# A change to a kernel

A Trainium2 kernel in Tile for eight cores. Each change is traced through the code before it is run; then its result is given, and at the end why.

## The inputs

From the reference program:

~~~python
kernel_name = 'mk_sandwich_d1_jaxref_r8_04eed4'
_drawn_inputs = setup_float32
def setup_float32(seed: int=0):
    np.random.seed(seed)
    _w = jnp.asarray
    def _L0_attn_setup():
        import jax, jax.numpy as jnp
        import numpy as np
        D_MODEL = 128
        NUM_HEADS = 16
        D_K = D_MODEL // NUM_HEADS
        B, S = (4, 256)
        key = jax.random.key(0)
        k1, k2, k3 = jax.random.split(key, 3)
        x = jax.random.normal(k1, (B, S, D_MODEL), dtype=jnp.float32)
        w_qkv = jax.random.normal(k2, (3, NUM_HEADS, D_K, D_MODEL), dtype=jnp.float32) / np.sqrt(D_MODEL)
        w_o = jax.random.normal(k3, (D_MODEL, D_MODEL), dtype=jnp.float32) / np.sqrt(D_MODEL)
        return {'x': x, 'w_qkv': w_qkv, 'w_o': w_o}
    _L0_attn_in = _L0_attn_setup()
    def _L0_ffn_setup():
        import jax, jax.numpy as jnp
        import numpy as np
        D_MODEL = 128
        DEPTH = 8
        M = 2 ** DEPTH
        N_INTERNAL = M - 1
        B, T = (8, 512)
        def _leaf_probs(gate):
            BT = gate.shape[0]
            lp = jnp.ones((BT, M), dtype=gate.dtype)
            for level in range(DEPTH):
                n = 2 ** level
                half = M // (2 * n)
                g = gate[:, n - 1:2 * n - 1]
                f = jnp.stack([1.0 - g, g], axis=-1)
                f = jnp.broadcast_to(f[..., None], (BT, n, 2, half))
                lp = lp * f.reshape(BT, M)
            return lp
        key = jax.random.key(0)
        ks = jax.random.split(key, 7)
        x = jax.random.normal(ks[0], (B, T, D_MODEL), dtype=jnp.float32)
        Wq = jax.random.normal(ks[1], (D_MODEL, D_MODEL), dtype=jnp.float32) * 0.02
        routers = jax.random.normal(ks[2], (N_INTERNAL, D_MODEL), dtype=jnp.float32) * 0.02
        leaf_keys = jax.random.normal(ks[3], (M, D_MODEL), dtype=jnp.float32) * 0.02
        leaf_values = jax.random.normal(ks[4], (M, D_MODEL), dtype=jnp.float32) * 0.02
        Wout_w = jax.random.normal(ks[5], (D_MODEL, D_MODEL), dtype=jnp.float32) * 0.02
        Wout_b = jax.random.normal(ks[6], (D_MODEL,), dtype=jnp.float32) * 0.02
        return {'x': x, 'Wq': Wq, 'routers': routers, 'leaf_keys': leaf_keys, 'leaf_values': leaf_values, 'Wout_w': Wout_w, 'Wout_b': Wout_b}
    _L0_ffn_in = _L0_ffn_setup()
    _d = {'L0_attn_x': _L0_attn_in['x'], 'L0_attn_w_qkv': _L0_attn_in['w_qkv'], 'L0_attn_w_o': _L0_attn_in['w_o'], 'L0_ffn_Wq': _L0_ffn_in['Wq'], 'L0_ffn_routers': _L0_ffn_in['routers'], 'L0_ffn_leaf_keys': _L0_ffn_in['leaf_keys'], 'L0_ffn_leaf_values': _L0_ffn_in['leaf_values'], 'L0_ffn_Wout_w': _L0_ffn_in['Wout_w'], 'L0_ffn_Wout_b': _L0_ffn_in['Wout_b']}
    _x0 = _d['L0_attn_x']
    _d['L0_attn_x'] = jax.random.normal(jax.random.fold_in(jax.random.key(0), 1), (32, 256, 128), dtype=_x0.dtype)
    del _x0
    return _d
def setup_float32(seed=0):
    import zlib
    import numpy as np
    out = dict(_drawn_inputs(seed))
    spreads = {}
    factors = {'L0_ffn_Wq': 8.0,
     'L0_ffn_routers': 8.0,
     'L0_ffn_leaf_values': 7.314,
     'L0_ffn_Wout_w': 7.051}
    for name, (base, spread) in spreads.items():
        noise = np.random.default_rng([zlib.crc32(name.encode()), seed]).standard_normal(out[name].shape)
        drawn = base * np.exp(spread * noise) if base else spread * noise
        out[name] = jnp.asarray(drawn.astype(out[name].dtype))
    for name, factor in factors.items():
        out[name] = (out[name] * factor).astype(out[name].dtype)
    return out
def setup_inputs():
    return {k: jnp.asarray(v).astype(jnp.bfloat16) for k, v in setup_float32(0).items()}
~~~

## The kernel

This version passes the check below. Parts that the changes do not touch are left out, as marked.

~~~python
import numpy as np
from concourse import mybir, bass
from concourse.libnrt import PhysicalAddress, get_dma_mask_from_physical, logical_to_physical_core_id
F32 = mybir.dt.float32
BF = mybir.dt.bfloat16
ALU = mybir.AluOpType
ACT = mybir.ActivationFunctionType
NS = 4
NWARM = 38
PR = {"a": [12.6, 15.88, 16.92, 17.05, 17.22], "b0": [21.46, -7.58, 18.42, 45.75], "b1": [-49.49, 16.31, 40.1, 73.46],
      "n": [-21.18, 12.58, 30.92, 10.53, -5.48], "c": [-15.84, 11.18, 14.03, 45.74, 14.0],
      "pp": 10.49, "gp": 16.94, "grel": 5404, "prel": 7515, "wrel": 40000, "nw": 24, "slack": 60, "pm": [168, 24, 162, 212]}
I32 = mybir.dt.int32
VERBOSE = True
def input_shard_spec():
    return {"L0_attn_x": (("core_a", "core_b", "hbm"), None, None)}
def _bitrev(v, k):
    r = 0
    for i in range(k):
        r |= ((v >> i) & 1) << (k - 1 - i)
    return r
def _tables():
    pr = np.zeros((256, 256), np.float32)
    for k in range(8):
        n = 1 << k
        for j in range(n):
            pr[n - 1 + _bitrev(j, k), n + j] = 1.0
    pl = np.zeros((256, 256), np.float32)
    for c in range(128):
        a = _bitrev(c, 8)
# ... lines 31 to 38 left out
    pl = pl.reshape(2, 128, 256).transpose(1, 0, 2).reshape(128, 512)
    return m8, np.ascontiguousarray(np.concatenate([pr, pl], 1))
LAT = {"pe": 200, "act": 165, "dve": 140, "pool": 75, "sp": 0}
class Slot:
    def __init__(self, sched, pool, tag, shape, dt):
        self.sched, self.pool, self.tag, self.shape, self.dt = sched, pool, tag, shape, dt
        self.t = None
        self.release = None
    def get(self):
        if self.t is None:
            self.t = self.pool.tile(self.shape, self.dt, name=self.tag)
        return self.t
class Sched:
    def __init__(self, caps):
        self.ops = []
        self.pen = {}
        self.caps = caps
    def op(self, eng, dur, fn, deps=(), prio=0, alloc=None, free=()):
        if not isinstance(eng, dict):
            f = fn
            eng, fn = {eng: dur}, lambda e: f()
        self.ops.append([eng, None, fn, [d for d in deps if d is not None], prio, alloc, list(free), None])
        return len(self.ops) - 1
    def order(self, t0=0, slack=40):
        ops = self.ops
        n = len(ops)
        end = [None] * n
        succ = [[] for _ in range(n)]
        need = [0] * n
        for i, o in enumerate(ops):
            need[i] = len(o[3])
            for d in o[3]:
                succ[d].append(i)
        cand = {}
        def add(i):
            for e in ops[i][0]:
                r = t0
                for d in ops[i][3]:
                    de = ops[d][7]
                    r = max(r, end[d] + (0 if de == e == "pe" or ops[d][1] == 0 else LAT.get(de, 0)))
                cand.setdefault(e, {})[i] = r
        for i in range(n):
# ... lines 81 to 141 left out
        self.end = end
        return sched
    def emit(self, **kw):
        sched = self.order(**kw)
        for _, i in sched:
            self.ops[i][2](self.ops[i][7])
        return sched
def kernel(tc, ins, outs):
    nc = tc.nc
    out = outs[0]
    x = ins["L0_attn_x"]
    EPS = 1e-5
    ISQ = 1.0 / np.sqrt(8.0)
    V, P, A, T, G = nc.vector, nc.tensor, nc.scalar, nc.tensor, nc.gpsimd
    with tc.sbuf_pool(name="const", bufs=1) as cp, \
            tc.sbuf_pool(name="pp", bufs=16) as ppool, \
            tc.psum_pool(name="sc", bufs=3) as psc, \
            tc.psum_pool(name="po", bufs=1) as pso, \
            tc.psum_pool(name="pa", bufs=1) as psa, \
            tc.psum_pool(name="pm", bufs=1) as psm:
        S = Sched({"sc": 3, "O": 1, "m": 1, "c0": 1, "c1": 1, "c2": 1, "pt": 16})
        direct = []
        def op(eng, dur, fn, deps=(), prio=0, alloc=None, free=()):
            if direct:
                fn(next(iter(eng))) if isinstance(eng, dict) else fn()
                return None
            return S.op(eng, dur, fn, deps, prio, alloc, free)
        def slot(tag, shape, dt):
            pool = {"sc": psc, "O": pso, "m": psa, "pt": ppool}.get(tag, psm)
            return Slot(S, pool, tag, shape, dt)
        def tile(shape, dt, name):
            return cp.tile(shape, dt, name="f" + name if direct else name)
# ... lines 174 to 176 left out
        ptab = nc.inline_tensor(pnp)
        xts = [tile([128, 2, 128], BF, f"x{s}") for s in range(NS)]
        m8 = tile([128, 8], F32, "m8")
        wqkv = tile([128, 3, 128], BF, "wqkv")
# ... lines 181 to 187 left out
        def dma(eng, o, i, deps=(), prio=0):
            q = {"sp": nc.sync, "actq": nc.scalar, "poolq": nc.gpsimd}[eng]
            return op({"sp": "sp", "actq": "act", "poolq": "pool"}[eng], 600, lambda: q.dma_start(out=o, in_=i), deps, prio)
        def load(eng, o, i, deps=(), prio=0):
            d = dma(eng, o, i, deps, prio)
            k = "dl%d" % len(S.ops)
            return op(k, {"sp": 1750, "actq": 2300, "poolq": 3200}[eng], lambda: None, [d])
        xv = lambda s: x[s].rearrange("(b p) m -> p b m", p=128)
        ld_x = [None] * NS
        ld_x[0] = load("sp", xts[0][:], xv(0), prio=-10)
        ld_m8 = load("actq", m8[:], m8tab[:], prio=-10)
        ld_wqkv = load("sp", wqkv[:], ins["L0_attn_w_qkv"].rearrange("c h k m -> (h k) c m"), prio=-9)
        ld_x[1] = load("sp", xts[1][:], xv(1), prio=-8)
        z_rt = op("dve", 140, lambda: V.memset(rt[:], 0.0), prio=-10)
        ld_wo = load("sp", wo[:], ins["L0_attn_w_o"][:, :], prio=-7)
        ld_wq = load("sp", wq[:], ins["L0_ffn_Wq"][:, :], prio=-6)
        ld_rt0 = load("sp", rt[:, 0, :], ins["L0_ffn_routers"][0:128, :], [z_rt], prio=-6)
        ld_rt1 = load("sp", rt[0:127, 1, :], ins["L0_ffn_routers"][128:255, :], [z_rt], prio=-6)
        ld_x[2] = load("sp", xts[2][:], xv(2), prio=-5)
        ld_lv = load("sp", lv[:], ins["L0_ffn_leaf_values"].rearrange("(c p) d -> p c d", p=128), prio=-4)
        ld_wout = load("sp", wout[:], ins["L0_ffn_Wout_w"][:, :], prio=-3)
        ld_bb = load("sp", bb[:], ins["L0_ffn_Wout_b"].rearrange("(p o) -> p o", o=1), prio=-2)
        ld_x[3] = load("sp", xts[3][:], xv(3), prio=-1)
        ident_t = tile([128, 128], BF, "ident")
        ident = ident_t[:]
        mhalf = tile([128, 2], F32, "mhalf")
        mneg = tile([128, 4, 128], BF, "mneg")
        cen_t = tile([128, 128], BF, "cen")
        cen = cen_t[:]
        mask = tile([128, 8, 128], BF, "mask")
        mask4 = mask[:].rearrange("p (a b) n -> p a b n", a=2)
        wz = tile([128, 512], BF, "wz")
        def mk_ident():
            G.memset(ident, 0.0)
            G.affine_select(out=ident, in_=ident, pattern=[[1, 128]], compare_op=ALU.not_equal,
                            fill=1.0, base=0, channel_multiplier=-1)
        c_ident = op("pool", 500, mk_ident, prio=-10)
        c_mhalf = op("pool", 50, lambda: G.memset(mhalf[:], -0.5), prio=-10)
        ld_perm = load("poolq", perm[:], ptab[:], [c_mhalf], prio=2)
        pr = perm[:, 0:512].rearrange("p (c n) -> p c n", c=2)
        pl = perm[:, 512:1024].rearrange("p (c n) -> p c n", c=2)
        def mk_mneg():
            V.memset(mneg[:], 0.0)
        c_mn0 = op("dve", 140, mk_mneg, prio=-9)
        c_mneg = op("pool", 600, lambda: G.affine_select(
            out=mneg[:], in_=mneg[:], pattern=[[0, 4], [1, 128]], compare_op=ALU.is_ge,
            fill=-30000.0, base=0, channel_multiplier=-1), [c_mn0], prio=-9)
        c_cen = op("dve", 102, lambda: V.tensor_scalar(out=cen, in0=ident, scalar1=-1.0 / 128, scalar2=None, op0=ALU.add),
                   [c_ident], prio=1)
        m8b = m8[:].rearrange("p (a o) -> p a o", o=1)
        c_mask = op("act", 960, lambda: A.copy(out=mask[:], in_=m8b.to_broadcast([128, 8, 128])), [ld_m8], prio=-5)
        c_wz = op("dve", 140, lambda: V.memset(wz[:], 0.0), prio=-20)
        vaug = [tile([128, 2, 16, 9], BF, f"vaug{k}") for k in range(NS)]
        c_va = [op("dve", 80, lambda k=k: V.memset(vaug[k][:].rearrange("p b h k -> p (b h) k")[:, :, 8:9], 1.0), prio=-9 + k)
                for k in range(NS)]
        def warm(deps=()):
            sl = slot("sc", [128, 4, 128], F32)
            def f():
                t = sl.get()
                T.matmul(t[:, 0, :], lhsT=wz[:, 0:128], rhs=wz[:, 0:128], start=True, stop=True)
            return op("pe", 107, f, [c_wz, *deps], prio=90, alloc=sl, free=[sl])
        for _ in range(NWARM):
            warm()
        def evac(n, dst, src, deps, prio, free=(), psbf=False, engs=("dve", "act"), scale=None):
            cost = {"dve": 65 + n / (1.92 if psbf else .96), "act": 52 + n / 1.2}
            def f(e):
                if e == "dve" and scale is None:
                    V.tensor_copy(out=dst(), in_=src())
                elif e == "dve":
                    V.tensor_scalar(out=dst(), in0=src(), scalar1=scale, scalar2=None, op0=ALU.mult)
                elif scale is None:
                    A.copy(out=dst(), in_=src())
                else:
                    A.mul(out=dst(), in_=src(), mul=scale)
            return op({k: cost[k] for k in engs}, 0, f, deps, prio, free=free)
        wT = tile([128, 3, 128], BF, "wT")
        def stage(name, n, mms, deps, prio, scale=None, tag="c0", dt=F32):
            sl = slot(tag, [128, n], F32)
            t = tile([128, n], BF, name)
            def f():
                ps = sl.get()
                for k, (lhsT, rhs) in enumerate(mms):
                    T.matmul(ps[:], lhsT=lhsT, rhs=rhs, start=k == 0, stop=k == len(mms) - 1)
            a = op("pe", n / 2 * len(mms), f, deps, prio, alloc=sl)
            return t, evac(n, lambda: t[:], lambda: sl.get()[:], [a], prio, [sl], scale=scale)
        w_sl = slot("c0", [128, 3, 128], BF)
        def f():
            ps = w_sl.get()
            for c in range(3):
                T.transpose(ps[:, c, :], wqkv[:, c, :], ident)
        a = op("pe", 200, f, [ld_wqkv, c_ident], -2, alloc=w_sl)
        r_wT = evac(384, lambda: wT[:], lambda: w_sl.get()[:], [a], -2, [w_sl], True)
        PP = PR["pp"]
        p_rel = op("rel_p", PR["prel"], lambda: None)
        woTC, r_wo = stage("woTC", 128, [(wo[:], cen)], [ld_wo, c_cen, p_rel], PP)
        rtp, r1 = stage("rtp", 256, [(rt[:, c, :], pr[:, c, :]) for c in range(2)], [ld_rt0, ld_rt1, ld_perm, p_rel], PP)
        g0, r2 = stage("g0", 256, [(wq[:], rtp[:])], [r1, ld_wq], PP)
        GT, r_GT = stage("GT", 256, [(cen, g0[:])], [r2, c_cen], PP, 0.5)
        lvt, r3 = stage("lvt", 256, [(lv[:, c, :], pl[:, c, :]) for c in range(2)], [ld_lv, ld_perm, p_rel], PP, tag="c1")
        woc, r4 = stage("woc", 128, [(wout[:], cen)], [ld_wout, c_cen, p_rel], PP, tag="c2")
        bbc = bb[:].to_broadcast([128, 128])
        LV2 = []
        r_LV = []
        for c in range(2):
            t, r = stage(f"LV2{c}", 128, [(lvt[:, c * 128:(c + 1) * 128], woc[:])] + [(bbc, cen)] * (c == 0), [r3, r4, ld_bb], PP, tag="c1")
            LV2.append(t)
            r_LV.append(r)
        def stats(src, nt, name, deps, prio, free=()):
            mv = tile([128, nt, 2], F32, name)
            st = tile([128, nt, 6], F32, name + "s")
            r = []
            for b in range(nt):
                a = op("dve", 202, lambda b=b: V.bn_stats(out=st[:, b, :], in_=src()[:, b, :]), deps, prio)
                r.append(op("dve", 75, lambda b=b: V.bn_aggr(out=mv[:, b, :], in_=st[:, b, :]), [a], prio))
            return mv, r
        sqe = tile([128, 1], F32, "sqe")
        c_sqe = op("pool", 50, lambda: G.memset(sqe[:], float((EPS / 128) ** 0.5)), prio=-9)
        def var0(src, nt, name, deps, prio):
            mv = tile([128, nt, 2], F32, name)
            st = tile([128, nt, 6], F32, name + "s")
            jk = tile([128, nt, 128], BF, name + "j")
            got = {}
            r = []
            def f(e, b):
                if e == "act":
                    A.activation(out=jk[:, b, :], in_=src()[:, b, :], func=ACT.Square, scale=float(128 ** -.5),
                                 bias=sqe[:, 0:1], accum_out=mv[:, b, 1:2])
                else:
                    V.bn_stats(out=st[:, b, :], in_=src()[:, b, :])
                    got[b] = True
            def g(b):
                if b in got:
                    V.bn_aggr(out=mv[:, b, :], in_=st[:, b, :])
            def h(b):
                if b in got:
                    V.tensor_scalar(out=mv[:, b, 1:2], in0=mv[:, b, 1:2], scalar1=EPS, scalar2=None, op0=ALU.add)
            for b in range(nt):
                a = op({"dve": 200, "act": 345}, 0, lambda e, b=b: f(e, b), deps + [c_sqe], prio)
                if not direct:
                    S.pen[a] = {"dve": 480}
                c = op({"dve": lambda a=a: 75 if S.ops[a][7] == "dve" else 0}, 0, lambda e, b=b: g(b), [a], prio)
                r.append(op({"dve": lambda a=a: 70 if S.ops[a][7] == "dve" else 0}, 0, lambda e, b=b: h(b), [c], prio))
            return mv, r
        epst = tile([128, 2], F32, "epst")
        c_eps = op("pool", 50, lambda: G.memset(epst[:], EPS), prio=-9)
        def rstd_of(mv, nt, name, deps, prio, add=True):
            r = tile([128, nt], F32, name)
            if not add:
                return r, op("pool", 345 + 160 * nt, lambda: G.tensor_tensor(
                    out=r[:], in0=mv[:, :, 1], in1=mhalf[:, 0:nt], op=ALU.pow), deps + [c_mhalf], prio)
            t = tile([128, nt], F32, name + "e")
            def f(e):
                if e == "dve":
                    V.tensor_scalar(out=t[:], in0=mv[:, :, 1], scalar1=EPS, scalar2=None, op0=ALU.add)
                else:
                    G.tensor_tensor(out=t[:], in0=mv[:, :, 1], in1=epst[:, 0:nt], op=ALU.add)
            a = op({"dve": 70, "pool": 145}, 0, f, deps + [c_eps], prio)
            b = op("pool", 345 + 160 * nt, lambda: G.tensor_tensor(out=r[:], in0=t[:], in1=mhalf[:, 0:nt], op=ALU.pow),
                   [a, c_mhalf], prio)
            return r, b
        qvs = [tile([128, 2, 4, 256], BF, f"qv{s}") for s in range(NS)]
        vep = [tile([128, 2], F32, f"vep{s}") for s in range(NS)]
        ve1, r_ve1, r_qv, r_va = {}, {}, {}, {}
        def stage_a(s, bs, prio):
            nt = len(bs)
            xt = xts[s][:, bs[0]:bs[-1] + 1, :]
            sl = slice(bs[0] * 128, bs[-1] * 128 + 128)
            sfx = f"_{s}_{bs[0]}"
            mv, r = stats(lambda: xt, nt, "mv1" + sfx, [ld_x[s]], prio)
            rs, a_rs = rstd_of(mv, nt, "rs1" + sfx, r, prio)
            a_vp = op("dve", 70, lambda: V.tensor_scalar(out=vep[s][:, bs[0]:bs[-1] + 1], in0=mv[:, :, 1], scalar1=1.0 + EPS,
                                                         scalar2=None, op0=ALU.add), r, prio + 3)
            nm = tile([128, nt], F32, "nm" + sfx)
            a_nm = op("dve", 70, lambda: V.tensor_scalar(out=nm[:], in0=mv[:, :, 0], scalar1=-1.0, scalar2=None, op0=ALU.mult), r, prio + .01)
            xs = tile([128, nt, 128], BF, "xs" + sfx)
            r = []
            for b in range(nt):
                r_ve1[(s, bs[b])] = a_vp
                r.append(op({"dve": 223, "pool": 421}, 0, lambda e, b=b: (V if e == "dve" else G).tensor_scalar(
                    out=xs[:, b, :], in0=xt[:, b, :], scalar1=nm[:, b:b + 1],
                    scalar2=rs[:, b:b + 1], op0=ALU.add, op1=ALU.mult), [a_rs, a_nm], prio))
            p1 = slot("m", [128, nt * 128], BF)
            def f():
                ps = p1.get()
                for b in range(nt):
                    T.transpose(ps[:, b * 128:(b + 1) * 128], xs[:, b, :], ident)
            a = op("pe", 65 * nt, f, r + [c_ident], prio, alloc=p1)
            xT = tile([128, nt * 128], BF, "xT" + sfx)
            a = evac(128 * nt, lambda: xT[:], lambda: p1.get()[:], [a], prio, [p1], True)
            p2 = slot("m", [128, 2, nt * 128], F32)
            def f():
                ps = p2.get()
                for c in range(2):
                    T.matmul(ps[:, c, :], lhsT=wT[:, c, :], rhs=xT[:], start=True, stop=True)
            b = op("pe", 110 * nt, f, [a, r_wT], prio, alloc=p2)
            qk = tile([128, 2, nt * 128], BF, "qk" + sfx)
            b = evac(256 * nt, lambda: qk[:], lambda: p2.get()[:], [b], prio, [p2])
            qv = qvs[s]
            def msk(q):
                V.tensor_tensor(
                    out=qv[:, q, :, sl].rearrange("p j (b n) -> p j b n", n=128),
                    in0=qk[:, q].rearrange("p (b n) -> p b n", n=128).unsqueeze(1).to_broadcast([128, 4, nt, 128]),
                    in1=mask4[:, q].unsqueeze(2).to_broadcast([128, 4, nt, 128]), op=ALU.mult)
            rr = [op("dve", 70 + 267 * nt, lambda: msk(0), [b, c_mask], prio)]
            if nt == 1:
                rr.append(op("dve", 70 + 267 * nt, lambda: msk(1), [b, c_mask], prio))
            else:
                for k in range(4):
                    rr.append(op({"dve": 196, "pool": 445}, 0, lambda e, k=k: (V if e == "dve" else G).tensor_scalar(
                        out=qv[:, 1, k, sl], in0=qk[:, 1], scalar1=m8[:, 4 + k:5 + k], scalar2=1.0,
                        op0=ALU.mult, op1=ALU.mult), [b, ld_m8], prio + .1 * k))
            for k in bs:
                r_qv[(s, k)] = rr
            p3 = slot("m", [128, nt, 128], F32)
            def f():
                ps = p3.get()
                for b in range(nt):
                    T.matmul(ps[:, b, :], lhsT=xT[:, b * 128:(b + 1) * 128], rhs=wT[:, 2, :], start=True, stop=True)
            b = op("pe", 60 * nt, f, [a, r_wT], prio + .5, alloc=p3)
            b = evac(128 * nt, lambda: vaug[s][:, bs[0]:bs[-1] + 1, :, 0:8],
                     lambda: p3.get()[:].rearrange("p b (h k) -> p b h k", h=16), [b, c_va[s]], prio + .5, [p3])
            for k in bs:
                r_va[(s, k)] = b
        def unit(s, i, tb, sb, pemask, prio):
            qv = qvs[s]
            sl = slot("sc", [128, 4, 128], F32)
            pt = slot("pt", [128, 4, 128], BF)
            pm = tb == sb and pemask
            def f():
                ps = sl.get()
                T.matmul(ps[:], lhsT=qv[:, 1, i, tb * 128:(tb + 1) * 128],
                         rhs=qv[:, 0, :, sb * 128:(sb + 1) * 128], start=True, stop=not pm)
                if pm:
                    T.matmul(ps[:], lhsT=ident, rhs=mneg[:], start=False, stop=True)
            a = op("pe", 230 * (1 + pm), f, r_qv[(s, tb)] + r_qv[(s, sb)] + [c_mneg if pm else None], prio, alloc=sl)
            def g():
                A.activation(out=pt.get()[:], in_=sl.get()[:], func=ACT.Exp, scale=ISQ)
            a = op("act", 478, g, [a], prio, alloc=pt, free=[sl])
            if tb == sb and not pemask:
                a = op("pool", 579, lambda: G.affine_select(
                    out=pt.get()[:], in_=pt.get()[:], pattern=[[0, 4], [1, 128]],
                    compare_op=ALU.is_ge, fill=0.0, base=0, channel_multiplier=-1), [a], prio)
            return pt, a
        def pv(s, i, b, O, srcs, prio, first, dO):
            va = vaug[s]
            n = len(srcs)
            def f():
                o = O.get()
                for j in range(4):
                    h = 4 * i + j
                    for k, (pt, tb, _) in enumerate(srcs):
                        T.matmul(o[:, b, h, :], lhsT=pt.get()[:, j, :], rhs=va[:, tb, h, :], start=k == 0, stop=k == n - 1)
            return op("pe", 30 * 4 * n, f, [r for _, _, r in srcs] + [r_va[(s, tb)] for _, tb, _ in srcs] + dO, prio + .2,
                      alloc=O if first else None, free=[pt for pt, _, _ in srcs])
        def tile0(s, O, prio, b=0):
            r = []
            for i in range(4):
                p, a = unit(s, i, 0, 0, bool(PR["pm"][s] >> i & 1), prio + .01 * i)
                r.append(pv(s, i, b, O, [(p, 0, a)], prio + .01 * i, i == 0, r[:1]))
            return r
        def tile1(s, O, prio, b=0, first=None):
            r = []
            for i in range(4):
                p, a = unit(s, i, 0, 1, False, prio + .01 * i)
                q, c = unit(s, i, 1, 1, bool(PR["pm"][s] >> (4 + i) & 1), prio + .01 * i)
                r.append(pv(s, i, b, O, [(p, 0, a), (q, 1, c)], prio + .01 * i, first is None and i == 0, first or r[:1]))
            return r
        def norm(s, O, nt, b0, deps, prio):
            rs = tile([128, nt, 16], F32, f"rsum{s}_{b0}")
            at = tile([128, nt, 16, 8], BF, f"at{s}_{b0}")
            a = op("dve", 65 + 133 * nt, lambda: V.reciprocal(out=rs[:], in_=O.get()[:, :, :, 8]), deps, prio)
            a = op("dve", 65 + 133 * nt, lambda: V.tensor_tensor(
                out=at[:], in0=O.get()[:, :, :, 0:8], in1=rs[:].unsqueeze(3).to_broadcast([128, nt, 16, 8]), op=ALU.mult),
                [a], prio, free=[O])
            return at, a
        ress = [tile([128, 2, 128], BF, f"res{s}") for s in range(NS)]
        r_res = {}
        def stage_c(s, bs, at, r_at, prio, tag):
            nt = len(bs)
            sfx = f"_{s}_{bs[0]}"
            xt = xts[s][:, bs[0]:bs[-1] + 1, :]
            sb = lambda shape, dt, name: tile(shape, dt, name + sfx)
            p1 = slot(tag, [128, nt, 128], BF)
            def f():
                ps = p1.get()
                for b in range(nt):
                    T.transpose(ps[:, b, :], at[:, b].rearrange("p h k -> p (h k)"), ident)
            a = op("pe", 60 * nt, f, [r_at], prio, alloc=p1)
            aT = sb([128, nt, 128], BF, "aT")
            a = evac(128 * nt, lambda: aT[:], lambda: p1.get()[:], [a], prio, [p1], True)
            p2 = slot(tag, [128, nt, 128], F32)
            def f():
                ps = p2.get()
                for b in range(nt):
                    T.matmul(ps[:, b, :], lhsT=aT[:, b, :], rhs=woTC[:], start=True, stop=True)
            a_y = op("pe", 60 * nt, f, [a, r_wo], prio, alloc=p2)
            mv2, r = var0(lambda: p2.get(), nt, "mv2" + sfx, [a_y], prio)
            rs2, a_rs2 = rstd_of(mv2, nt, "rs2" + sfx, r, prio, False)
            junk = sb([128, nt, 128], BF, "junk")
            cov = sb([128, nt], F32, "cov")
            a_cov = [op("dve", 215, lambda b=b: V.tensor_tensor_reduce(
                out=junk[:, b, :], in0=p2.get()[:, b, :], in1=xt[:, b, :], scale=2.0 / 128, scalar=0.0,
                op0=ALU.mult, op1=ALU.add, accum_out=cov[:, b:b + 1]), [a_y], prio + .1) for b in range(nt)]
            x1 = sb([128, nt, 128], BF, "x1")
            a_x1 = [op("dve", 263, lambda b=b: V.scalar_tensor_tensor(
                out=x1[:, b, :], in0=p2.get()[:, b, :], scalar=rs2[:, b:b + 1],
                in1=xt[:, b, :], op0=ALU.mult, op1=ALU.add), [a_rs2], prio,
                free=[p2] if b == nt - 1 else []) for b in range(nt)]
            vb = bs[0]
            v3 = sb([128, nt], F32, "v3")
            rs3 = sb([128, nt], F32, "rs3")
            ng = {"dve": 75, "pool": 145}
            E = lambda e: V if e == "dve" else G
            t3 = sb([128, nt], F32, "t3")
            a = op("dve", 75, lambda: V.scalar_tensor_tensor(
                out=v3[:], in0=rs2[:], scalar=-EPS, in1=cov[:], op0=ALU.mult, op1=ALU.add), [a_rs2] + a_cov, prio)
            a = [op("dve", 70, lambda b=b: V.scalar_tensor_tensor(
                out=t3[:, b:b + 1], in0=v3[:, b:b + 1], scalar=rs2[:, b:b + 1], in1=vep[s][:, vb + b:vb + b + 1],
                op0=ALU.mult, op1=ALU.add), [a] + [r_ve1[(s, b_)] for b_ in bs], prio) for b in range(nt)]
            v3 = t3
            a_rs3 = op("pool", 345 + 160 * nt, lambda: G.tensor_tensor(out=rs3[:], in0=v3[:], in1=mhalf[:, 0:nt], op=ALU.pow),
                       a, prio)
            p3 = slot(tag, [128, nt, 128], BF)
            def f():
                ps = p3.get()
                for b in range(nt):
                    T.transpose(ps[:, b, :], x1[:, b, :], ident)
            a = op("pe", 60 * nt, f, a_x1, prio, alloc=p3)
            x1T = sb([128, nt, 128], BF, "x1T")
            a = evac(128 * nt, lambda: x1T[:], lambda: p3.get()[:], [a], prio, [p3], True)
            p4 = slot(tag, [128, nt, 256], F32)
            def f():
                ps = p4.get()
                for b in range(nt):
                    T.matmul(ps[:, b, :], lhsT=x1T[:, b, :], rhs=GT[:], start=True, stop=True)
            a = op("pe", 115 * nt, f, [a, r_GT], prio, alloc=p4)
            th = sb([128, nt, 256], BF, "th")
            a = [op("act", 358, lambda b=b: A.activation(out=th[:, b, :], in_=p4.get()[:, b, :], func=ACT.Tanh, scale=rs3[:, b:b + 1]),
# ... lines 526 to 532 left out
            if nt == 1:
                fs = []
                for k in (1, 3, 5):
                    n = 1 << k
                    F = sb([128, 2, 2, n], BF, f"F{k}")
# ... lines 538 to 560 left out
            def f():
                ps = p5.get()
                for b in range(nt):
                    for c in range(2):
                        T.transpose(ps[:, b, c, :], l7[:, b, c, :], ident)
# ... lines 566 to 569 left out
            def f():
                ps = p6.get()
                for b in range(nt):
                    for c in range(2):
                        T.matmul(ps[:, b, :], lhsT=lpT[:, b, c, :], rhs=LV2[c][:], start=c == 0, stop=c == 1)
# ... lines 575 to 583 left out
        def mk_bdm():
            G.memset(bdm[:], 1.0)
            b3 = bdm[:].rearrange("p (a b) -> p a b", b=8)
            G.affine_select(out=b3, in_=b3, pattern=[[-8, 16], [0, 8]], compare_op=ALU.is_ge, fill=0.0, base=0, channel_multiplier=1)
            G.affine_select(out=b3, in_=b3, pattern=[[8, 16], [0, 8]], compare_op=ALU.is_ge, fill=0.0, base=7, channel_multiplier=-1)
# ... lines 589 to 598 left out
        def gmm(tag, pairs, deps, n=128):
            sl = slot(tag, [128, len(pairs), n], F32)
            def f():
                ps = sl.get()
                for k, (a, b) in enumerate(pairs):
                    T.matmul(ps[:, k, :], lhsT=a, rhs=b, start=True, stop=True)
            return sl, op("pe", 60 * len(pairs), f, deps, PR["gp"], alloc=sl)
# ... lines 606 to 628 left out
        def exact_attention(s, bs, at, tag):
            qv, va = qvs[s], vaug[s]
            for b in bs:
                W = 128 * (b + 1)
                for i in range(4):
                    for jj in range(2):
                        ps = psm.tile([128, 2, 256], F32, name=tag)
# ... lines 636 to 647 left out
                    for t in range(b + 1):
                        ps = psm.tile([128, 4, 128], BF, name=tag)
# ... lines 650 to 652 left out
                    ps = psm.tile([128, 4, 8], F32, name=tag)
# ... lines 654 to 662 left out
        for s in range(NS - 1):
            O = slot("O", [128, 2, 16, 9], F32)
            r0 = tile0(s, O, PR["b0"][s])
            r1_ = tile1(s, O, PR["b1"][s], 1, r0[:1])
# ... lines 667 to 669 left out
        O = slot("O", [128, 1, 16, 9], F32)
        at, a = norm(s, O, 1, 0, tile0(s, O, PR["b0"][s]), PR["n"][s])
        stage_c(s, [0], at, a, PR["c"][s], "c0")
        O2 = slot("O", [128, 1, 16, 9], F32)
        at, a = norm(s, O2, 1, 1, tile1(s, O2, PR["b1"][s]), PR["n"][s + 1])
        stage_c(s, [1], at, a, PR["c"][s + 1], "c1")
        w_rel = op("rel_w", PR["wrel"], lambda: None)
        for _ in range(PR["nw"]):
            warm([w_rel])
        recv = [nc.dram_tensor(f"recv{s}", [8, 2, 128, 128], BF) for s in range(NS)]
        pieces = [(0, [0, 1]), (1, [0, 1]), (2, [0, 1]), (3, [0]), (3, [1])]
        cc_box = []
        def send(k):
# ... lines 683 to 686 left out
            for arm in tc.SwitchCoreId([mybir.EngineType.Pool], n=128):
                rank = arm.logical % 8
                if rank == 0:
                    if k == 0:
                        cc.wait_entry_barrier(synchronizes=[r[:] for r in recv])
                    cc.wait_inc(sem, 7 * 8, acquire=[recv[s][1:8, b0:b1]])
                else:
                    tgt = logical_to_physical_core_id(arm.logical - rank, arm.node_id_4)
# ... lines 695 to 698 left out
        for k, (s, bs) in enumerate(pieces):
# ... lines 700 to 719 left out
        with tc.If(unsafe > 0):
# ... lines 721 to 726 left out
            with tc.collective(replica_groups=[list(range(8))], shared_outs=[every[:]], sems=1, stream="exact") as cc:
                for s in range(NS):
                    cc.remote_dma_broadcast_einops(every[:, s], ress[s][:].rearrange("p b m -> p (b m)"), remote_sem=cc.sems[0],
                                                   repeat="R p f -> S p R f")
                cc.wait_inc(cc.sems[0], 16 * NS, acquire=[every[:]])
            for s in range(NS):
                for b in range(2):
                    nc.sync.dma_start(out=o5[s, b], in_=every[:, s].rearrange("p r (b m) -> b p r m", b=2)[b])
~~~

## The check

Each version is built for the chip and then run in the instruction-level simulator with its race detector on. The run must end, and the outputs must be finite and agree with the reference within bounds. A version can fail by a data race, a semaphore race, a deadlock, NaN or inf, wrong values, a read of memory that it has not written, or a refusal by the build. The simulator fills memory that was never written with NaN and refuses most reads of bytes that still belong to an earlier tile. Tile gives a tile its slot at its first write; tiles of one tag take their slots in the order in which the code first writes them, while other ready work may be reordered; a deadlock over slots is found when the kernel is built.

## Change 1, to the kernel above

~~~diff
--- before.py
+++ after.py
@@ -9,7 +9,7 @@
 NWARM = 38
 PR = {"a": [12.6, 15.88, 16.92, 17.05, 17.22], "b0": [21.46, -7.58, 18.42, 45.75], "b1": [-49.49, 16.31, 40.1, 73.46],
       "n": [-21.18, 12.58, 30.92, 10.53, -5.48], "c": [-15.84, 11.18, 14.03, 45.74, 14.0],
-      "pp": 10.49, "gp": 16.94, "grel": 5404, "prel": 7515, "wrel": 40000, "nw": 24, "slack": 60, "pm": [168, 24, 162, 212]}
+      "pp": 10.49, "gp": 16.94, "grel": 5404, "prel": 7515, "pen": [0, 0, 0, 400, 400], "wrel": 40000, "nw": 24, "slack": 60, "pm": [168, 24, 162, 212]}
 I32 = mybir.dt.int32
 VERBOSE = True
 def input_shard_spec():
@@ -211,7 +211,7 @@
         ident_t = tile([128, 128], BF, "ident")
         ident = ident_t[:]
         mhalf = tile([128, 2], F32, "mhalf")
-        mneg = tile([128, 4, 128], BF, "mneg")
+        mneg = tile([128, 2, 64], BF, "mneg")
         cen_t = tile([128, 128], BF, "cen")
         cen = cen_t[:]
         mask = tile([128, 8, 128], BF, "mask")
@@ -229,9 +229,12 @@
         def mk_mneg():
             V.memset(mneg[:], 0.0)
         c_mn0 = op("dve", 140, mk_mneg, prio=-9)
-        c_mneg = op("pool", 600, lambda: G.affine_select(
-            out=mneg[:], in_=mneg[:], pattern=[[0, 4], [1, 128]], compare_op=ALU.is_ge,
-            fill=-30000.0, base=0, channel_multiplier=-1), [c_mn0], prio=-9)
+        def mk_mneg2():
+            G.affine_select(out=mneg[:], in_=mneg[:], pattern=[[0, 2], [1, 64]], compare_op=ALU.is_ge,
+                            fill=-30000.0, base=64, channel_multiplier=-1)
+            G.affine_select(out=mneg[0:64, 1, :], in_=mneg[0:64, 1, :], pattern=[[1, 64]], compare_op=ALU.is_ge,
+                            fill=-30000.0, base=0, channel_multiplier=-1)
+        c_mneg = op("pool", 400, mk_mneg2, [c_mn0], prio=-9)
         c_cen = op("dve", 102, lambda: V.tensor_scalar(out=cen, in0=ident, scalar1=-1.0 / 128, scalar2=None, op0=ALU.add),
                    [c_ident], prio=1)
         m8b = m8[:].rearrange("p (a o) -> p a o", o=1)
@@ -240,6 +243,12 @@
         vaug = [tile([128, 2, 16, 9], BF, f"vaug{k}") for k in range(NS)]
         c_va = [op("dve", 80, lambda k=k: V.memset(vaug[k][:].rearrange("p b h k -> p (b h) k")[:, :, 8:9], 1.0), prio=-9 + k)
                 for k in range(NS)]
+        vlo = tile([128, NS, 2, 4, 4, 9], BF, "vlo")
+        vl1 = vlo[:].rearrange("p s b (k a) j e -> p (s b k) a (j e)", a=2)
+        vl2 = vlo[:].rearrange("p s b (k a) j e -> p (s b k) a j e", a=2)
+        c_vl0 = op({"dve": 660, "pool": 1400}, 0, lambda e: (V if e == "dve" else G).memset(vlo[:], 0.0), prio=-3)
+        c_vl = [op({"dve": 150, "pool": 150}, 0, lambda e, a=a: (V if e == "dve" else G).memset(
+            vl2[64 * a:64 * a + 64, :, a, :, 8], 1.0), [c_vl0], prio=-3) for a in range(2)]
         def warm(deps=()):
             sl = slot("sc", [128, 4, 128], F32)
             def f():
@@ -308,6 +317,7 @@
             jk = tile([128, nt, 128], BF, name + "j")
             got = {}
             r = []
+            bs0 = lambda nm: int(nm.split("_")[1]) + int(nm.split("_")[2])
             def f(e, b):
                 if e == "act":
                     A.activation(out=jk[:, b, :], in_=src()[:, b, :], func=ACT.Square, scale=float(128 ** -.5),
@@ -324,7 +334,7 @@
             for b in range(nt):
                 a = op({"dve": 200, "act": 345}, 0, lambda e, b=b: f(e, b), deps + [c_sqe], prio)
                 if not direct:
-                    S.pen[a] = {"dve": 480}
+                    S.pen[a] = {"dve": PR["pen"][bs0(name)]}
                 c = op({"dve": lambda a=a: 75 if S.ops[a][7] == "dve" else 0}, 0, lambda e, b=b: g(b), [a], prio)
                 r.append(op({"dve": lambda a=a: 70 if S.ops[a][7] == "dve" else 0}, 0, lambda e, b=b: h(b), [c], prio))
             return mv, r
@@ -398,59 +408,93 @@
                         op0=ALU.mult, op1=ALU.mult), [b, ld_m8], prio + .1 * k))
             for k in bs:
                 r_qv[(s, k)] = rr
-            p3 = slot("m", [128, nt, 128], F32)
+            p3 = slot("m", [128, nt, 192], F32)
+            wv_odd = wT[:, 2, :].rearrange("p (k a n) -> p k a n", a=2, n=32)[:, :, 1, :]
             def f():
                 ps = p3.get()
                 for b in range(nt):
-                    T.matmul(ps[:, b, :], lhsT=xT[:, b * 128:(b + 1) * 128], rhs=wT[:, 2, :], start=True, stop=True)
-            b = op("pe", 60 * nt, f, [a, r_wT], prio + .5, alloc=p3)
-            b = evac(128 * nt, lambda: vaug[s][:, bs[0]:bs[-1] + 1, :, 0:8],
-                     lambda: p3.get()[:].rearrange("p b (h k) -> p b h k", h=16), [b, c_va[s]], prio + .5, [p3])
+                    T.matmul(ps[:, b, 0:128], lhsT=xT[:, b * 128:(b + 1) * 128], rhs=wT[:, 2, :], start=True, stop=True)
+                    T.matmul(ps[64:128, b, 128:192], lhsT=xT[:, b * 128:b * 128 + 64], rhs=wv_odd, start=True, stop=True)
+            b = op("pe", 95 * nt, f, [a, r_wT], prio + .5, alloc=p3)
+            b0, b1 = bs[0], bs[-1] + 1
+            r0 = evac(128 * nt, lambda: vaug[s][:, b0:b1, :, 0:8],
+                      lambda: p3.get()[:, :, 0:128].rearrange("p b (h k) -> p b h k", h=16), [b, c_va[s]], prio + .5)
+            vs = vlo[:, s].rearrange("p b (k a) j e -> p b k a j e", a=2)
+            r1, r2 = [], []
+            for c in range(2):
+                lst = c == 1
+                for q in range(b0, b1):
+                    dst = lambda q=q, c=c: vs[64 * c:64 * c + 64, q, :, c, :, 0:8]
+                    src = (lambda q=q: p3.get()[0:64, q - b0, 0:128].rearrange("p (k a j e) -> p k a j e", k=2, a=2, j=4)[:, :, 0]) if c == 0 \
+                        else (lambda q=q: p3.get()[64:128, q - b0, 128:192].rearrange("p (k j e) -> p k j e", k=2, j=4))
+                    r1.append(evac(64, dst, src, [b, r0] + c_vl, prio + .5, [p3] if lst and q == b1 - 1 else []))
             for k in bs:
-                r_va[(s, k)] = b
-        def unit(s, i, tb, sb, pemask, prio):
-            qv = qvs[s]
-            sl = slot("sc", [128, 4, 128], F32)
-            pt = slot("pt", [128, 4, 128], BF)
-            pm = tb == sb and pemask
-            def f():
-                ps = sl.get()
-                T.matmul(ps[:], lhsT=qv[:, 1, i, tb * 128:(tb + 1) * 128],
-                         rhs=qv[:, 0, :, sb * 128:(sb + 1) * 128], start=True, stop=not pm)
-                if pm:
-                    T.matmul(ps[:], lhsT=ident, rhs=mneg[:], start=False, stop=True)
-            a = op("pe", 230 * (1 + pm), f, r_qv[(s, tb)] + r_qv[(s, sb)] + [c_mneg if pm else None], prio, alloc=sl)
+                r_va[(s, k)] = [r0] + r1
+        def expu(sl, a, prio, poolmask=False):
+            pt = slot("pt", [128, 512], BF)
             def g():
                 A.activation(out=pt.get()[:], in_=sl.get()[:], func=ACT.Exp, scale=ISQ)
             a = op("act", 478, g, [a], prio, alloc=pt, free=[sl])
-            if tb == sb and not pemask:
+            if poolmask:
                 a = op("pool", 579, lambda: G.affine_select(
-                    out=pt.get()[:], in_=pt.get()[:], pattern=[[0, 4], [1, 128]],
-                    compare_op=ALU.is_ge, fill=0.0, base=0, channel_multiplier=-1), [a], prio)
+                    out=pt.get()[:].rearrange("p (g n) -> p g n", n=64), in_=pt.get()[:].rearrange("p (g n) -> p g n", n=64),
+                    pattern=[[0, 8], [1, 64]], compare_op=ALU.is_ge, fill=0.0, base=64, channel_multiplier=-1), [a], prio)
             return pt, a
-        def pv(s, i, b, O, srcs, prio, first, dO):
+        def off_unit(s, i, prio):
+            qv = qvs[s]
+            sl = slot("sc", [128, 512], F32)
+            a = op("pe", 230, lambda: T.matmul(sl.get()[:], lhsT=qv[:, 1, i, 0:128], rhs=qv[:, 0, :, 128:256], start=True, stop=True),
+                   r_qv[(s, 0)] + r_qv[(s, 1)], prio, alloc=sl)
+            return expu(sl, a, prio)
+        def diag_unit(s, b, k, pemask, prio):
+            qv = qvs[s]
+            sl = slot("sc", [128, 512], F32)
+            t0 = b * 128
+            s0 = t0 + (64 if k < 2 else 0)
+            def f():
+                ps = sl.get()
+                for q in range(2):
+                    lhsT = qv[:, 1, 2 * k + q, t0:t0 + 128] if k < 2 else qv[:, 1, 2 * q:2 * q + 2, t0:t0 + 64]
+                    T.matmul(ps[:, q * 256:q * 256 + 256], lhsT=lhsT, rhs=qv[:, 0, :, s0:s0 + 64], start=True, stop=not pemask)
+                if pemask:
+                    T.matmul(ps[:], lhsT=ident, rhs=mneg[:, k // 2, :].unsqueeze(1).to_broadcast([128, 8, 64]), start=False, stop=True)
+            a = op("pe", 240 + 220 * pemask, f, r_qv[(s, b)] + [c_mneg if pemask else None], prio, alloc=sl)
+            return expu(sl, a, prio, not pemask)
+        def pv(s, k, b, tb, O, offs, S_, G_, prio, first, dO, last):
             va = vaug[s]
-            n = len(srcs)
-            def f():
-                o = O.get()
+            srcs = offs + [S_, G_]
+            def f():
+                o = O.get()[:, b].rearrange("p (i j) e -> p i j e", i=4)
                 for j in range(4):
-                    h = 4 * i + j
-                    for k, (pt, tb, _) in enumerate(srcs):
-                        T.matmul(o[:, b, h, :], lhsT=pt.get()[:, j, :], rhs=va[:, tb, h, :], start=k == 0, stop=k == n - 1)
-            return op("pe", 30 * 4 * n, f, [r for _, _, r in srcs] + [r_va[(s, tb)] for _, tb, _ in srcs] + dO, prio + .2,
-                      alloc=O if first else None, free=[pt for pt, _, _ in srcs])
+                    for q in range(2):
+                        i = 2 * k + q
+                        if offs:
+                            T.matmul(o[:, i, j, :], lhsT=offs[q][0].get()[:, j * 128:j * 128 + 128], rhs=va[:, 0, 4 * i + j, :],
+                                     start=True, stop=False)
+                        c = q * 256 + j * 64
+                        T.matmul(o[64:128, i, j, :], lhsT=S_[0].get()[:, c:c + 64], rhs=va[:, tb, 4 * i + j, :], start=not offs, stop=True)
+                    c = k * 256 + j * 64
+                    T.matmul(o[0:64, 2 * k:2 * k + 2, j, :], lhsT=G_[0].get()[:, c:c + 64], rhs=vlo[:, s, tb, 2 * k:2 * k + 2, j, :],
+                             start=not offs, stop=True)
+            return op("pe", 30 * (20 if offs else 12), f, [x[1] for x in srcs] + r_va[(s, tb)] + (r_va[(s, 0)] if offs else []) + dO,
+                      prio + .2, alloc=O if first else None, free=[x[0] for x in srcs if last or x is not G_])
         def tile0(s, O, prio, b=0):
             r = []
-            for i in range(4):
-                p, a = unit(s, i, 0, 0, bool(PR["pm"][s] >> i & 1), prio + .01 * i)
-                r.append(pv(s, i, b, O, [(p, 0, a)], prio + .01 * i, i == 0, r[:1]))
+            S0 = diag_unit(s, 0, 0, bool(PR["pm"][s] & 1), prio)
+            G_ = diag_unit(s, 0, 2, True, prio + .01)
+            r.append(pv(s, 0, b, 0, O, [], S0, G_, prio, True, [], False))
+            S1 = diag_unit(s, 0, 1, bool(PR["pm"][s] & 2), prio + .02)
+            r.append(pv(s, 1, b, 0, O, [], S1, G_, prio + .02, False, r[:1], True))
             return r
         def tile1(s, O, prio, b=0, first=None):
             r = []
-            for i in range(4):
-                p, a = unit(s, i, 0, 1, False, prio + .01 * i)
-                q, c = unit(s, i, 1, 1, bool(PR["pm"][s] >> (4 + i) & 1), prio + .01 * i)
-                r.append(pv(s, i, b, O, [(p, 0, a), (q, 1, c)], prio + .01 * i, first is None and i == 0, first or r[:1]))
+            G_ = None
+            for k in range(2):
+                p = prio + .02 * k
+                S_ = diag_unit(s, 1, k, bool(PR["pm"][s] >> (4 + k) & 1), p)
+                offs = [off_unit(s, 2 * k, p), off_unit(s, 2 * k + 1, p)]
+                G_ = G_ or diag_unit(s, 1, 2, True, p)
+                r.append(pv(s, k, b, 1, O, offs, S_, G_, p, first is None and k == 0, first or r[:1], k == 1))
             return r
         def norm(s, O, nt, b0, deps, prio):
             rs = tile([128, nt, 16], F32, f"rsum{s}_{b0}")
~~~

### Trace

1. The diff, hunk by hunk.
 - `PR` gains `"pen"`, a list of five scheduling costs.
 - `mneg` shrinks from [128,4,128] to [128,2,64]. It is built by one memset and two `affine_select` calls (`mk_mneg2`).
 - New SBUF tile `vlo` [128,4,2,4,4,9] BF, with a zero memset and two memsets of 1.0.
 - `var0` reads `PR["pen"][bs0(name)]`.
 - In `stage_a`, `p3` (tag "m") goes from 128 to 192 columns per block. A second matmul writes partitions 64:128, and several evacuations fill `vlo`. `r_va` becomes a list.
 - `unit` is replaced by `expu`, `off_unit` and `diag_unit` (tags "sc" and "pt").
 - `pv`, `tile0` and `tile1` are rewritten, still on tag "O".

2. Cost index. `bs0` splits a name such as `mv2_3_1` into "mv2", "3", "1" and gives 4, the last index of five entries. `mv2_0_0` gives 0. The read stands under `if not direct`. Closed.

3. Mask contents. In the first select the kept condition is 64 + n - p >= 0. For slice 0 the query is 64+n and the key is p, which is the causal rule. For slice 1, partitions 64..127 hold key p-64, so p-64 <= n is again right. The second select sets partitions 0..63 to p <= n. Both selects run on Pool in one op and touch SBUF only. Partitions 0..63 belong to the same Q7 cores in both, and Tile adds the dependency waits. Closed.

4. `vlo`. It takes 4·2·4·4·9·2 = 2304 bytes per partition, and `mneg` gives back 768, so growth is small. The memset of 0.0 covers every byte. The 1.0 memsets go to column 8 for (a=0, partitions 0..63) and (a=1, partitions 64..127), after `c_vl0`. The group (s b k) has strides 288, 144 and 72 with counts 4, 2 and 2, so the merge is regular. `vl1` is never used.
 The evacuations write [64,2,4,8] from equal shapes: for c=0 the even i of `p3[0:64, q-b0, 0:128]`, for c=1 `p3[64:128, q-b0, 128:192]`. The other half of each column stays zero, which gives the block-diagonal form that `pv` needs. Readers depend on the `r_va` list. Closed.

5. `p3`. With nt=2 it is 2·192·4 = 1536 bytes, inside one 2 KiB bank. `wv_odd` is [128,2,32], or 64 columns. The second matmul has M=64 and output start partition 64, which the Trainium skill's TensorE page allows as a column tile. Does its `start=True` damage the first matmul's result? It clears bits and not data, and nothing accumulates into `p3` afterwards. Closed for values.

6. Release of `p3`. Only the evacuation with `lst and q == b1 - 1` carries `[p3]`. The others have the same priority, may use the other engine, and have no edge to it. Could one be emitted after the next "m" tile is written? The body of `order` is left out in part, so this stays possible and undecided.

7. `diag_unit` shapes. For k=0, b=0: t0=0, s0=64. The lhsT is 128 keys of i=q, and rhs is [128,4,64] = 256 columns into `ps[:, q*256:q*256+256]`. For k=2, lhsT is [128,2,64], giving 128 output partitions: i=2q on 0..63 and i=2q+1 on 64..127. s0=t0. The mask operand is 8·64 = 512 columns. Counts agree, and 512 fp32 fill exactly one bank.

8. `diag_unit` accumulation. With `pemask` true the issue order on TensorE is:
 - q=0, `start=True, stop=False`, columns 0..255, partitions 0..127;
 - q=1, `start=True, stop=False`, columns 256..511, same bank, same four quadrants;
 - mask, `start=False, stop=True`, columns 0..511.
 Does the second start leave the first half's bits alone? The Trainium skill's PSUM page says that a start clears the written bits over the whole 2 KiB bank in every quadrant it writes, and that a later matmul without it overwrites where the bit is clear. By hand: after q=0, bits 0..255 are set. After q=1, bits 0..255 are clear and 256..511 are set. The mask matmul therefore overwrites columns 0..255 with 0 or -30000 and adds only on 256..511. The scores of q=0 are lost.

9. Which units take that path? `G_ = diag_unit(s, 0, 2, True, prio + .01)` and `G_ or diag_unit(s, 1, 2, True, p)` always do, for every s. After Exp, columns 0..255 of G hold exactly 1 or 0. Hence for queries 0..63 of each block, heads with i=0 and i=1 get equal weights over their allowed keys in the diagonal block instead of softmax weights. That is finite, since column 8 of the sum still counts at least one key. S units also take it where `PR["pm"]` has the bit: 168 has bit 5 (k=1 in tile1), while its bits 0, 1 and 4 are clear.

10. `pv` in `tile0`, `offs=[]`. S has `start=True` on `o[64:128, i, j, :]`, G has `start=True` on `o[0:64, 2k:2k+2, j, :]`. Each output is written once, and clearing bits harms no finished data. `c = k*256 + j*64` picks G's half q=k, which holds i=2k and 2k+1 and matches `vlo[..., 2k:2k+2, j, :]`. Closed apart from G's contents.

11. `pv` in `tile1`, with `offs`. O is [128,2,16,9] F32, 1152 bytes, one bank. First trip, k=0, j=0:
 - q=0: off matmul, `start=True`, i=0, partitions 0..127, sets bits of i=0's nine columns; S adds on 64:128;
 - q=1: off matmul, `start=True`, i=1, clears the bank's bits in all quadrants, including i=0's on 0..63; S adds on 64:128;
 - G, `start=False`, `o[0:64, 0:2, 0, :]`: i=1 adds, i=0 overwrites.
 So for even i the contribution of key block 0 vanishes for queries 0..63 of block 1. The middle trip j=2 and the last, k=1, j=3 (i=2 and 3), repeat it. This holds on every schedule, because TensorE matmuls complete in program order and these are emitted by one function.

12. Slots of "pt". `G_` is freed only with `last`, at k=1. When `first` is given, `first or r[:1]` gives k=1 of `tile1` no edge to k=0, so k=1 could free G before k=0 reads it. The priorities differ by .02 in favour of k=0; the selection rule is left out in part. Possible only.

13. Does anything repair the values? `tc.If(unsafe > 0)` guards an exact path, but the lines setting `unsafe` are left out, and no printed line compares the softmax results with it. The lost scores feed `norm` and then `stage_c` directly.

14. Weighing. Steps 8 and 11 are certain on every schedule, and by the PSUM page's rule for the chip they corrupt half of the heads for half of the queries with finite numbers. Steps 6 and 12 are only possible and depend on unseen scheduling. Operand forms in steps 5 and 7 show no illegal item. The forecast is finite wrong values, first from the G score tile whose first half loses its scores to the mask matmul.

Verdict before the run: it gives wrong values (chance of passing: 8 in 100).

### Result

The version was refused by the build.

~~~text
AssertionError: matmul: the stationary operand (lhsT) lowers to [[2048, 128], [256, 2], [1, 64]], which must be a [K, M] pattern with exactly one free dimension (got 3 dims including the partition dim); slice or rearrange lhsT so its free dims merge (the compiler back end: "RHS AP can only have one free dimension")
~~~

## Trying a fix

The refused operand belongs to the G form of `diag_unit`: at k=2, `lhsT` is `qv[:, 1, 2 * q:2 * q + 2, t0:t0 + 64]`. `qv` has 2·4·256 = 2048 elements per partition, so the message's [2048, 128] is the partition dim, [256, 2] the two i planes and [1, 64] the keys. A plane step of 256 is not 64, so the free dims cannot merge. Step 7 counted the columns and passed this form. The repair needs one stationary run of 64 keys per i, written to output partitions 0:64 and 64:128. The same lines hold step 8's lost scores, and `pv` holds step 11's: each accumulation group must finish before the next start in its quadrants. Masks are therefore added per group, and G is multiplied per i. Steps 6 and 12 leave the releases of `p3` and G unordered against other readers, so both get an edge.

~~~diff
--- before.py
+++ after.py
@@ -428,5 +428,6 @@
                     src = (lambda q=q: p3.get()[0:64, q - b0, 0:128].rearrange("p (k a j e) -> p k a j e", k=2, a=2, j=4)[:, :, 0]) if c == 0 \
                         else (lambda q=q: p3.get()[64:128, q - b0, 128:192].rearrange("p (k j e) -> p k j e", k=2, j=4))
-                    r1.append(evac(64, dst, src, [b, r0] + c_vl, prio + .5, [p3] if lst and q == b1 - 1 else []))
+                    fin = lst and q == b1 - 1
+                    r1.append(evac(64, dst, src, [b, r0] + c_vl + (r1 if fin else []), prio + .5, [p3] if fin else []))
             for k in bs:
                 r_va[(s, k)] = [r0] + r1
@@ -455,8 +456,10 @@
                 ps = sl.get()
                 for q in range(2):
-                    lhsT = qv[:, 1, 2 * k + q, t0:t0 + 128] if k < 2 else qv[:, 1, 2 * q:2 * q + 2, t0:t0 + 64]
-                    T.matmul(ps[:, q * 256:q * 256 + 256], lhsT=lhsT, rhs=qv[:, 0, :, s0:s0 + 64], start=True, stop=not pemask)
-                if pemask:
-                    T.matmul(ps[:], lhsT=ident, rhs=mneg[:, k // 2, :].unsqueeze(1).to_broadcast([128, 8, 64]), start=False, stop=True)
+                    for i, lo, hi in ([(2 * k + q, 0, 128)] if k < 2 else [(2 * q, 0, 64), (2 * q + 1, 64, 128)]):
+                        dst = ps[lo:hi, q * 256:q * 256 + 256]
+                        T.matmul(dst, lhsT=qv[:, 1, i, t0:t0 + hi - lo], rhs=qv[:, 0, :, s0:s0 + 64], start=True, stop=not pemask)
+                        if pemask:
+                            T.matmul(dst, lhsT=ident_t[:, lo:hi], rhs=mneg[:, k // 2, :].unsqueeze(1).to_broadcast([128, 4, 64]),
+                                     start=False, stop=True)
             a = op("pe", 240 + 220 * pemask, f, r_qv[(s, b)] + [c_mneg if pemask else None], prio, alloc=sl)
             return expu(sl, a, prio, not pemask)
@@ -474,7 +477,7 @@
                         c = q * 256 + j * 64
                         T.matmul(o[64:128, i, j, :], lhsT=S_[0].get()[:, c:c + 64], rhs=va[:, tb, 4 * i + j, :], start=not offs, stop=True)
-                    c = k * 256 + j * 64
-                    T.matmul(o[0:64, 2 * k:2 * k + 2, j, :], lhsT=G_[0].get()[:, c:c + 64], rhs=vlo[:, s, tb, 2 * k:2 * k + 2, j, :],
-                             start=not offs, stop=True)
+                        c = k * 256 + j * 64
+                        T.matmul(o[0:64, i, j, :], lhsT=G_[0].get()[:, c:c + 64], rhs=vlo[:, s, tb, i, j, :],
+                                 start=not offs, stop=True)
             return op("pe", 30 * (20 if offs else 12), f, [x[1] for x in srcs] + r_va[(s, tb)] + (r_va[(s, 0)] if offs else []) + dO,
                       prio + .2, alloc=O if first else None, free=[x[0] for x in srcs if last or x is not G_])
@@ -495,5 +498,5 @@
                 offs = [off_unit(s, 2 * k, p), off_unit(s, 2 * k + 1, p)]
                 G_ = G_ or diag_unit(s, 1, 2, True, p)
-                r.append(pv(s, k, b, 1, O, offs, S_, G_, p, first is None and k == 0, first or r[:1], k == 1))
+                r.append(pv(s, k, b, 1, O, offs, S_, G_, p, first is None and k == 0, (first or []) + r[:1], k == 1))
             return r
         def norm(s, O, nt, b0, deps, prio):
~~~

Every stationary operand now has one free dim of 64 or 128. Each score group gets its mask before another start can clear its bits, and each head's block-0 product, S and G are summed before the next head starts, so the values should agree. `vlo` is zero on the other half, so G per i is exact. The slots keep their sizes. The main risk is a schedule shifted by the two edges, or a fault in left-out lines that the refusal hid. Chance of passing: 77 in 100.

The patched version passed the check.

The run confirms that the patched version builds and agrees with the reference; it was not run on a chip. The patch cures the refusal. "each accumulation group must finish before the next start" is one way: a single first start also works. G's product over two i at once is given up, so `pv` issues 24 matmuls with `offs`, not 20. No run tested the accumulation hunks or the two edges alone.

## Why change 1 failed

The deciding rule comes from the message: the stationary operand must be a [K, M] pattern with exactly one free dimension. The kernel before the change kept to it, because `unit` took a single `i` and one run, `tb * 128:(tb + 1) * 128`, from `qv`. Only the k = 2 branch of `diag_unit` spans two planes, and every `tile0` and `tile1` builds it for `G_`.

The trace in hindsight. Step 7 went wrong. It wrote "lhsT is [128,2,64], giving 128 output partitions" and closed on "Counts agree": it counted elements but never formed the access pattern. Step 14 repeated the error with "Operand forms in steps 5 and 7 show no illegal item", and so forecast wrong values where the build refuses the kernel. Its "half of the heads for half of the queries" is also too small a count. For queries 0..63 of block 1, steps 8 and 11 together reach the heads of i = 0, 1 and 2, and by step 9 an S unit with its `PR["pm"]` bit set loses scores for queries 64..127 too.

Steps 8 and 11 found a second fault by the zero-region rule of the Trainium skill's PSUM page: a later `start=True` clears an unfinished sum's bits. No run shows it alone, since the failing version was never built and the patched version mends it together with the refused operand.

The suspicions of steps 6 and 12 stay undecided: the patched version adds an edge for each, and no run shows that either was needed. Step 6 has one slip. It says that the other evacuations have no edge to the releasing one, but `r0` does, since every `vlo` evacuation has `[b, r0] + c_vl` as its dependencies. Only the other `vlo` evacuations lacked such an edge.

To carry over. When a change gives a matmul outside DoubleRow a new lhsT slice, write out its step and count pairs from the tile's shape: the free dims must merge into one, so a contiguous partial inner range of more than one element under a multi-element outer range is refused even when the element count is right.
